# Edge stage: end-of-stage waits on the Activation queue, covering the zero fill of the far fragment rows

A Trainium2 kernel in raw Bass, reviewed for correctness before it was run.

## The reference

~~~python
import numpy as np
import jax
import jax.numpy as jnp
def _softmax(x, axis=-1):
    return jax.nn.softmax(x, axis=axis)
def _gelu(x):
    return jax.nn.gelu(x, approximate=True)
def _silu(x):
    return jax.nn.silu(x)
def _sigmoid(x):
    return jax.nn.sigmoid(x)
def _layernorm(x, axis=-1, eps=1e-05):
    m = jnp.mean(x, axis=axis, keepdims=True)
    v = jnp.var(x, axis=axis, keepdims=True)
    return (x - m) / jnp.sqrt(v + eps)
def _scatter_add(tgt, idx, src, axis=0):
    return tgt.at[idx].add(src)
def _segment_sum(src, seg, n):
    return jax.ops.segment_sum(src, seg, n)
kernel_name = 'mk_gps_d1_gnn_r8_47b6bc'
def setup_inputs(seed: int=0):
    np.random.seed(seed)
    _w = jnp.asarray
    def _rec_inputs():
        import jax
        import jax.numpy as jnp
        _gk = jax.random.key(seed)
        x = -0.0003713 + 1 * jax.random.normal(jax.random.fold_in(_gk, 1), (12500, 256), jnp.float32)
        _s = jax.random.randint(jax.random.fold_in(_gk, 2), (100000,), 0, 12500, jnp.int32)
        _d = jax.random.randint(jax.random.fold_in(_gk, 3), (100000,), 0, 12500, jnp.int32)
        _loop = jnp.arange(12500, dtype=jnp.int32)
        src = jnp.concatenate([_s, _d, _loop])
        dst = jnp.concatenate([_d, _s, _loop])
        _o = jnp.argsort(dst, stable=True)
        src = src[_o]
        dst = dst[_o]
        return (x, src, dst)
    x, src, dst = _rec_inputs()
    def _L0_gnn_setup():
        import jax, jax.numpy as jnp
        import numpy as np
        NEG_SLOPE = 0.2
        EPS = 1e-08
        N, E, IN_F, OUT_F, H = (6250, 100000, 256, 32, 8)
        key = jax.random.key(seed)
        k1, k2, k3, k4, k5 = jax.random.split(key, 5)
        x = jax.random.normal(k1, (N, IN_F), dtype=jnp.float32)
        edge_index = jax.random.randint(k2, (2, E), 0, N, dtype=jnp.int32)
        bw = float(np.sqrt(6.0 / (IN_F + OUT_F)))
        W = jax.random.uniform(k3, (H, IN_F, OUT_F), minval=-bw, maxval=bw, dtype=jnp.float32)
        ba = float(np.sqrt(6.0 / (OUT_F + 1)))
        a_src = jax.random.uniform(k4, (H, OUT_F), minval=-ba, maxval=ba, dtype=jnp.float32)
        a_dst = jax.random.uniform(k5, (H, OUT_F), minval=-ba, maxval=ba, dtype=jnp.float32)
        return {'x': x, 'edge_index': edge_index, 'W': W, 'a_src': a_src, 'a_dst': a_dst}
    _L0_gnn_all = _L0_gnn_setup()
    _L0_gnn_in = {k: v for k, v in _L0_gnn_all.items() if k in ('W', 'a_src', 'a_dst')}
    del _L0_gnn_all
    def _L0_mix_setup():
        import jax, jax.numpy as jnp
        import numpy as np
        DIM = 256
        HEADS = 4
        HEAD_DIM = DIM // HEADS
        MLP_HIDDEN = DIM * 3
        B, N = (8, 512)
        EPS = 1e-05
        def _layernorm(x, g, b):
            mu = jnp.mean(x, axis=-1, keepdims=True)
            var = jnp.mean(jnp.square(x - mu), axis=-1, keepdims=True)
            return (x - mu) * jax.lax.rsqrt(var + EPS) * g + b
        key = jax.random.key(seed)
        ks = jax.random.split(key, 8)
        s = 0.02
        return {'x': jax.random.normal(ks[0], (B, N, DIM), dtype=jnp.float32), 'w_qkv': jax.random.normal(ks[1], (DIM, 3 * DIM), dtype=jnp.float32) * s, 'b_qkv': jnp.zeros((3 * DIM,), dtype=jnp.float32), 'norm_g': jnp.ones((DIM,), dtype=jnp.float32), 'norm_b': jnp.zeros((DIM,), dtype=jnp.float32), 'w_fc1': jax.random.normal(ks[2], (DIM, MLP_HIDDEN), dtype=jnp.float32) * s, 'b_fc1': jnp.zeros((MLP_HIDDEN,), dtype=jnp.float32), 'w_fc2': jax.random.normal(ks[3], (MLP_HIDDEN, DIM), dtype=jnp.float32) * s, 'b_fc2': jnp.zeros((DIM,), dtype=jnp.float32)}
    _L0_mix_all = _L0_mix_setup()
    _L0_mix_in = {k: v for k, v in _L0_mix_all.items() if k in ('w_qkv', 'b_qkv', 'norm_g', 'norm_b', 'w_fc1', 'b_fc1', 'w_fc2', 'b_fc2')}
    del _L0_mix_all
    def _L0_ffn_setup():
        import jax, jax.numpy as jnp
        import numpy as np
        B, T, D, H, E = (16, 512, 256, 512, 8)
        key = jax.random.key(seed)
        ks = jax.random.split(key, 5)
        x = jax.random.normal(ks[0], (B, T, D), dtype=jnp.float32)
        gate_w = jax.random.normal(ks[1], (D, E), dtype=jnp.float32) * 0.02
        gate_b = jnp.zeros((E,), dtype=jnp.float32)
        W1 = jax.random.normal(ks[2], (E, D, H), dtype=jnp.float32) * 0.02
        b1 = jnp.zeros((E, H), dtype=jnp.float32)
        W2 = jax.random.normal(ks[3], (E, H, D), dtype=jnp.float32) * 0.02
        b2 = jnp.zeros((E, D), dtype=jnp.float32)
        return {'x': x, 'gate_w': gate_w, 'gate_b': gate_b, 'W1': W1, 'b1': b1, 'W2': W2, 'b2': b2}
    _L0_ffn_all = _L0_ffn_setup()
    _L0_ffn_in = {k: v for k, v in _L0_ffn_all.items() if k in ('gate_w', 'gate_b', 'W1', 'b1', 'W2', 'b2')}
    del _L0_ffn_all
    return {'x': x, 'src': src, 'dst': dst, 'L0_gnn_W': _L0_gnn_in['W'], 'L0_gnn_a_src': _L0_gnn_in['a_src'], 'L0_gnn_a_dst': _L0_gnn_in['a_dst'], 'L0_mix_w_qkv': _L0_mix_in['w_qkv'], 'L0_mix_b_qkv': _L0_mix_in['b_qkv'], 'L0_mix_norm_g': _L0_mix_in['norm_g'], 'L0_mix_norm_b': _L0_mix_in['norm_b'], 'L0_mix_w_fc1': _L0_mix_in['w_fc1'], 'L0_mix_b_fc1': _L0_mix_in['b_fc1'], 'L0_mix_w_fc2': _L0_mix_in['w_fc2'], 'L0_mix_b_fc2': _L0_mix_in['b_fc2'], 'L0_ffn_gate_w': _L0_ffn_in['gate_w'], 'L0_ffn_gate_b': _L0_ffn_in['gate_b'], 'L0_ffn_W1': _L0_ffn_in['W1'], 'L0_ffn_b1': _L0_ffn_in['b1'], 'L0_ffn_W2': _L0_ffn_in['W2'], 'L0_ffn_b2': _L0_ffn_in['b2']}
def reference(x, src, dst, L0_gnn_W, L0_gnn_a_src, L0_gnn_a_dst, L0_mix_w_qkv, L0_mix_b_qkv, L0_mix_norm_g, L0_mix_norm_b, L0_mix_w_fc1, L0_mix_b_fc1, L0_mix_w_fc2, L0_mix_b_fc2, L0_ffn_gate_w, L0_ffn_gate_b, L0_ffn_W1, L0_ffn_b1, L0_ffn_W2, L0_ffn_b2):
    import jax
    import jax.numpy as jnp
    def _L0_gnn_ref(x, edge_index, W, a_src, a_dst):
        import jax, jax.numpy as jnp
        import numpy as np
        NEG_SLOPE = 0.2
        EPS = 1e-08
        N, E, IN_F, OUT_F, H = (6250, 100000, 256, 32, 8)
        num_nodes = x.shape[0]
        src, dst = (edge_index[0], edge_index[1])
        h = jnp.einsum('ni,hif->hnf', x, W)
        s_src = jnp.einsum('hnf,hf->hn', h, a_src)
        s_dst = jnp.einsum('hnf,hf->hn', h, a_dst)
        ea = (s_src[:, src] + s_dst[:, dst]).T
        ea = jnp.where(ea > 0, ea, NEG_SLOPE * ea)
        m = jax.ops.segment_max(ea, dst, num_segments=num_nodes)
        ea = jnp.exp(ea - m[dst])
        s = jax.ops.segment_sum(ea, dst, num_segments=num_nodes)
        ea = ea / (s[dst] + EPS)
        hn = jnp.transpose(h, (1, 0, 2))
        wf = hn[src] * ea[:, :, None]
        out = jax.ops.segment_sum(wf, dst, num_segments=num_nodes)
        return out.reshape(num_nodes, -1)
    def _L0_mix_ref(x, w_qkv, b_qkv, norm_g, norm_b, w_fc1, b_fc1, w_fc2, b_fc2):
        import jax, jax.numpy as jnp
        import numpy as np
        DIM = 256
        HEADS = 4
        HEAD_DIM = DIM // HEADS
        MLP_HIDDEN = DIM * 3
        B, N = (8, 512)
        EPS = 1e-05
        def _layernorm(x, g, b):
            mu = jnp.mean(x, axis=-1, keepdims=True)
            var = jnp.mean(jnp.square(x - mu), axis=-1, keepdims=True)
            return (x - mu) * jax.lax.rsqrt(var + EPS) * g + b
        Bx, Nx, C = x.shape
        scale = HEAD_DIM ** (-0.5)
        qkv = (x @ w_qkv + b_qkv).reshape(Bx, Nx, 3, HEADS, HEAD_DIM)
        qkv = jnp.transpose(qkv, (2, 0, 3, 1, 4))
        q, k, v = (qkv[0], qkv[1], qkv[2])
        k = k * scale
        attn = jnp.einsum('bhnd,bhne->bhde', k, v)
        attn = jax.nn.softmax(attn, axis=-1)
        xf = jnp.einsum('bhde,bhne->bhnd', attn, q)
        xf = jnp.transpose(xf, (0, 2, 1, 3)).reshape(Bx, Nx, C)
        x = x + xf
        h = _layernorm(x, norm_g, norm_b)
        h = jax.nn.gelu(h @ w_fc1 + b_fc1, approximate=False) @ w_fc2 + b_fc2
        return x + h
    def _L0_ffn_ref(x, gate_w, gate_b, W1, b1, W2, b2):
        import jax, jax.numpy as jnp
        import numpy as np
        B, T, D, H, E = (16, 512, 256, 512, 8)
        Bb, Tt, Dd = x.shape
        Ee = gate_w.shape[1]
        xf = x.reshape(-1, Dd)
        N = xf.shape[0]
        logits = xf @ gate_w + gate_b
        probs = jax.nn.softmax(logits, axis=-1)
        top2_vals, top2_idx = jax.lax.top_k(probs, 2)
        cw = jnp.zeros((N, Ee), dtype=xf.dtype).at[jnp.arange(N)[:, None], top2_idx].add(top2_vals)
        def step(acc, params):
            w1, bb1, w2, bb2, we = params
            h = jax.nn.gelu(xf @ w1 + bb1, approximate=False)
            y = h @ w2 + bb2
            return (acc + we[:, None] * y, None)
        out, _ = jax.lax.scan(step, jnp.zeros_like(xf), (W1, b1, W2, b2, cw.T))
        return out.reshape(Bb, Tt, Dd)
    edge_index = jnp.stack([src, dst])
    xn = _layernorm(x, axis=-1)
    x = x + _L0_gnn_ref(xn, edge_index, L0_gnn_W, L0_gnn_a_src, L0_gnn_a_dst) + _L0_mix_ref(xn[None], L0_mix_w_qkv, L0_mix_b_qkv, L0_mix_norm_g, L0_mix_norm_b, L0_mix_w_fc1, L0_mix_b_fc1, L0_mix_w_fc2, L0_mix_b_fc2)[0]
    x = x + _L0_ffn_ref(_layernorm(x, axis=-1)[None], L0_ffn_gate_w, L0_ffn_gate_b, L0_ffn_W1, L0_ffn_b1, L0_ffn_W2, L0_ffn_b2)[0]
    return x
_drawn_inputs = setup_inputs
def setup_inputs(seed=0):
    import zlib
    import numpy as np
    out = dict(_drawn_inputs(seed))
    spreads = {'L0_mix_b_qkv': (0.0, 0.1),
     'L0_mix_norm_g': (1.0, 0.6),
     'L0_mix_norm_b': (0.0, 0.8),
     'L0_mix_b_fc1': (0.0, 0.584),
     'L0_mix_b_fc2': (0.0, 0.1),
     'L0_ffn_gate_b': (0.0, 0.8),
     'L0_ffn_b1': (0.0, 0.8),
     'L0_ffn_b2': (0.0, 0.667)}
    factors = {'L0_ffn_gate_w': 4.28, 'L0_ffn_W1': 6.075, 'L0_ffn_W2': 5.688}
    for name, (base, spread) in spreads.items():
        noise = np.random.default_rng([zlib.crc32(name.encode()), seed]).standard_normal(out[name].shape)
        drawn = base * np.exp(spread * noise) if base else spread * noise
        out[name] = jnp.asarray(drawn.astype(out[name].dtype))
    for name, factor in factors.items():
        out[name] = (out[name] * factor).astype(out[name].dtype)
    return out
~~~

## The kernel before

This version failed with a semaphore race:

~~~text
SemaphoreRace: The program ends on core 0 but no engine of the core is ordered after these semaphore increments. Wait for each on core 0 before the program ends (a plain Pool drain also waits for Pool's own DMAs):
  semaphore $123 frag_zeroed: Activation (I-36127) (incremented it to 32)
~~~

Parts that the change does not touch are left out, as marked.

~~~python
from itertools import chain
import numpy as np
import concourse.bass as bass
from concourse import mybir
F32 = mybir.dt.float32
I32 = mybir.dt.int32
BF16 = mybir.dt.bfloat16
ALU = mybir.AluOpType
ACT = mybir.ActivationFunctionType
AX = mybir.AxisListType.X
P = 128
BIG = 1.0e30
LN_EPS = 1e-5
SEG_EPS = 1e-8
SLOPE = 0.2
N_NODES = 12500
N_EDGES = 212500
D = 256
KD = D // P
TILES = -(-N_NODES // P)
N_PAD = TILES * P
ST = 4
SUPERS = [(s, min(ST, TILES - s)) for s in range(0, TILES, ST)]
NS = len(SUPERS)
GH, GF = 8, 32
ROW = D + 2 * GH
CB = 16
GROUPS = -(-N_EDGES // (P * CB))
BLOCKS = -(-GROUPS * CB // P)
CHUNKS = BLOCKS * P
NEAR = 32
FAR = CHUNKS * NEAR
FRAGS = FAR + N_NODES + 1 + P
NOT_WIDE = FRAGS - (P - NEAR)
MIX_HEADS, MIX_HD = 4, 64
MLP = 768
MT = MLP // P
MIX_STEPS, MLP_STEPS, MLP_GROUPS, MERGE_FROM = 2 * NS + 16, 15 * NS, 97, 98
WINDOWS = [(b, min(4, BLOCKS - b)) for b in range(0, BLOCKS, 4)]
MERGE_STEPS = 17
EXPERTS, HID = 8, 512
HT = HID // P
SENT = D + 4
SUB = 2
ET = SUB * P
NR = 3
NK = 8
NF, NH, W = 3, 3, 2 * ST
AHEAD, NI, NW, NB = 3, 3, 4, 5
NOUT = 6
NXB, NXN, NXG = 3, 3, 3
ROUTE_STEPS = 4
LAG, TURN_LAG, TURN_GAP = 7, 12, 7
ROUNDS = [list(range(k, min(k + 2, NS))) for k in range(0, NS, 2)]
R_FIRST = [SUPERS[ks[0]][0] for ks in ROUNDS]
R_TILES = [sum(SUPERS[k][1] for k in ks) for ks in ROUNDS]
FULL = [max(-(-(2 * P * (f + n) - EXPERTS * (ET - 1)) // ET), 0) for f, n in zip(R_FIRST, R_TILES)]
FULL[0], FULL[-1] = 0, (2 * N_PAD + EXPERTS * (ET - 1)) // ET
SLOTS = FULL[-1]
ROUND_OF = [r for r in range(len(ROUNDS)) for _ in range(FULL[r] - (FULL[r - 1] if r else 0))]
MOST = max(ROUND_OF.count(r) for r in range(len(ROUNDS)))
REGION = N_PAD + ET
ZERO_ROWS = EXPERTS * REGION
# ... lines 64 to 81 left out
class Sems:
    def __init__(self, nc):
# ... lines 84 to 91 left out
        self.a_w, self.a_x, self.a_xt, self.a_h = new("a_weights_in"), several("a_x_in", NXB), several("a_xt_out", NXB), several("a_h_out", NXB)
        self.wcat, self.a_zero = new("wcat_ready"), new("frag_zeroed")
        self.xn, self.xnt, self.xt, self.h, self.hr, self.gram = (new(n) for n in (
            "xn_ready", "xn_turned", "xt_copied", "h_done", "h_copied", "gram_done"))
# ... lines 96 to 127 left out
MEET = {1: 5, 2: 10}
# ... lines 129 to 162 left out
MOMENT_STEPS = 14
# ... lines 164 to 183 left out
class Bufs:
    def __init__(self, nc, a, out):
        self.a, self.out = a, out
        dram = lambda name, shape: nc.dram_tensor(name, shape, F32, kind="Internal").ap()
# ... lines 188 to 196 left out
        self.banks = [nc.alloc_psum_tensor(f"bank{i}", [P, 512], F32) for i in range(8)]
        A = nc.alloc_sbuf_tensor
# ... lines 199 to 289 left out
ZERO = 1024
ZERO_ROWS_OF = divmod((FRAGS - FAR) * ROW, ZERO)
X_PAIRS = [SUPERS[i:i + 2] for i in range(0, NS, 2)]
TURNS = [(a, min(4, 2 * BLOCKS - a)) for a in range(0, 2 * BLOCKS, 4)]
# ... lines 294 to 314 left out
SPANS = [[(0, 512), (512, 1024)], [(1024, 1536), (1536, CHUNKS)]]
# ... lines 316 to 415 left out
ID_STEP = 3
SPAN_STEPS = (14, 16)
# ... lines 418 to 566 left out
def zeros_scalar(a, S, B):
    n, rest = ZERO_ROWS_OF
    x, frag = B.a["x"].tensor, B.frag.tensor
    a.dma_start(bass.AP(frag, FAR * ROW + n * ZERO, [[rest, 1], [1, rest]]), bass.AP(x, N_NODES * D, [[rest, 1], [1, rest]])).then_inc(S.a_zero, 16)
    a.dma_start(bass.AP(frag, FAR * ROW, [[ZERO, n], [1, ZERO]]), bass.AP(x, N_NODES * D, [[0, n], [1, ZERO]])).then_inc(S.a_zero, 16)
def rows_in(k):
    b = k % NXB
# ... lines 574 to 735 left out
BANK_Y, BANK_H = (7, 5), (6, 5)
# ... lines 737 to 796 left out
            yield
        pe.wait_ge(S.m_g, MT * (k + 1))
        for i in range(0, n, 2):
            for j in range(2):
                for m in range(MT):
                    t = pe.matmul(bank[BANK_Y[i // 2]][:, j * D:(j + 1) * D], B.m_hid[:, m, (i + j) * P:(i + j + 1) * P], B.mw2[:, m, :],
                                  start=(m == 0), stop=(m == MT - 1))
            t.then_inc(S.m_f2, 1)
            yield
        yield from idle(2 - n // 2)
        yield
def mlp_vector(v, vec, S, B):
    bank = B.banks
    v.wait_ge(S.m_pre, 1)
    vec(v.tensor_tensor(B.mb1[:, :], B.mb1[:, :], bank[7][:, 0:MT], ALU.add))
    vec(v.tensor_scalar(B.mw1[:, 0, :], B.mw1[:, 0, :], B.gcol[:, 0, 0:1], None, ALU.mult))
    v.tensor_scalar(B.mw1[:, 1, :], B.mw1[:, 1, :], B.gcol[:, 0, 1:2], None, ALU.mult).then_inc(S.m_ready, 1)
    for k, (s, n) in enumerate(SUPERS):
        v.wait_ge(S.m_xs, 16 * (k + 1))
        vec(v.tensor_tensor(B.m_xs[:, 0:n, :], B.m_xs[:, 0:n, :], B.mb2[:, :].unsqueeze(1).to_broadcast([P, n, D]), ALU.add))
        for i in range(0, n, 2):
            yield
            v.wait_ge(S.m_q, pairs_to(k - 1) + i // 2 + 1)
            v.wait_ge(S.m_o, 16 * k)
            vec(v.tensor_tensor(B.m_x2[:, i:i + 2, :], bank[BANK_Y[i // 2]][:, :].rearrange("p (t d) -> p t d", t=2),
                                B.bqa[:, :].unsqueeze(1).to_broadcast([P, 2, D]), ALU.add))
        yield from idle(2 - n // 2)
        v.wait_ge(vec.sem, vec.n)
        for step, _ in enumerate(moments(v, vec, B.m_x2, B.m_st, n), 1):
            if step % 7 == 0:
                yield
        v.wait_ge(S.m_tp, 2 * k)
        normalize(v, vec, B.m_x2, B.m_hn, B.m_st, n, S.m_hn)
        yield
        yield
        yield from idle(MT)
        for i in range(0, n, 2):
            yield
            x2 = B.m_x2[:, i:i + 2, :]
            v.wait_ge(S.m_f2, pairs_to(k - 1) + i // 2 + 1)
            v.tensor_tensor(x2, bank[BANK_Y[i // 2]][:, :].rearrange("p (t d) -> p t d", t=2), x2, ALU.add).then_inc(S.m_y, 1)
        yield from idle(2 - n // 2)
        v.wait_ge(S.m_y, pairs_to(k))
        v.tensor_tensor(B.m_x2[:, 0:n, :], B.m_x2[:, 0:n, :], B.m_xs[:, 0:n, :], ALU.add).then_inc(S.m_x3, 1)
        yield
def mlp_scalar(a, S, B):
    for k, (s, n) in enumerate(SUPERS):
        yield from idle(5)
        a.wait_ge(S.m_f1, MT * k)
        for kk in range(KD):
            a.wait_ge(S.m_tp, 2 * k + kk + 1)
            a.activation(B.m_hnt[:, kk, 0:n * P], B.banks[BANK_Y[kk]][:, 0:n * P], ACT.Copy).then_inc(S.m_t, 1)
        yield
        for m in range(MT):
            a.wait_ge(S.m_f1, MT * k + m + 1)
            a.wait_ge(S.m_f2, pairs_to(k - 1))
            a.activation(B.m_hid[:, m, 0:n * P], B.banks[BANK_H[m % 2]][:, 0:n * P], ACT.Gelu, bias=B.mb1[:, m:m + 1]).then_inc(S.m_g, 1)
            yield
        yield from idle(3)
class Beside:
    def __init__(self, *stages):
        self.steps, self.done, self.of = chain(*stages), 0, 0
    def __call__(self):
        self.of += 1
        mixed = min(self.of, MIX_STEPS)
        due = mixed + min((self.of - mixed) * MLP_STEPS // (4 * MLP_GROUPS - MIX_STEPS), MLP_STEPS)
        merged = max(self.of - 4 * MERGE_FROM, 0) * MERGE_STEPS * (len(WINDOWS) - 1) // (4 * (GROUPS - MERGE_FROM))
        while self.done < due + merged:
            next(self.steps)
            self.done += 1
def edges_pool(p, S, B, groups):
    for k in groups:
        b = k % NR
        for j in range(CB):
            col = k * CB + j
            if k >= NR:
                p.wait_ge(S.sum, (k - NR) * CB + j + 1)
            p.indirect_dma_start(out=B.rows[b][:, j, :], out_offset=None, in_=B.table[:, :],
                                 in_offset=bass.IndirectOffsetOnAxis(ap=B.srcix[:, col:col + 1], axis=0)).then_inc(S.rows_in[b], 16)
def edge_ids(sp, S, B, k):
    b = k % NR
    if k >= NR:
        sp.wait_ge(S.flags, k - NR + 1)
    for j, of in enumerate((B.dst, B.src)):
        sp.dma_start(B.dsr[b][:, j, :], bass.AP(of.tensor, k * CB * P, [[P, CB], [0, GH], [1, P]])).then_inc(S.ds_in[b], 16)
def edges_sync(sp, S, B):
    beside = Beside(mix_sync(sp, S, B), mlp_sync(sp, S, B), merge_sync(sp, S, B))
    for k in range(GROUPS):
        if NR <= k + 2 < GROUPS:
            edge_ids(sp, S, B, k + 2)
        for _ in range(3):
            beside()
        b = k % 2
        sums = 16 * CB * (k // 2)
        is_wide = sp.value_load(B.anyfar[0:1, k:k + 1], min_val=0, max_val=1)
        with sp.If(is_wide > 0):
            sp.wait_ge(S.a_zero, 32)
            sp.wait_ge(S.ev, CB * (k + 1))
            for j in range(CB):
                at = sp.value_load(B.far[0:1, k * CB + j:k * CB + j + 1], min_val=FAR + NEAR, max_val=NOT_WIDE)
                sp.dma_start(B.frag[bass.ds(at, P - NEAR), :], B.fout[b][NEAR:P, j, :], cond=at < NOT_WIDE,
                             bounds_check="skip_entire_dma").then_inc(S.far[b], 16)
                sp.wait_ge(S.far[b], sums + 16 * (j + 1))
        with sp.Else():
            sp.sem_inc(S.far[b], 16 * CB)
        beside()
    for _ in beside.steps:
        pass
def edges_tensor(pe, S, B):
    beside = Beside(mix_tensor(pe, S, B), mlp_tensor(pe, S, B), merge_tensor(pe, S, B))
    def turn_scores(k):
        pe.wait_ge(S.sce, k + 1)
        pe.wait_ge(S.oh, 2 * k)
        pe.wait_ge(S.inb, k)
        pe.transpose(B.banks[0][:, 0:P], B.sc_e[k % 2][:, 0, :], B.ident[:, :])
        pe.transpose(B.banks[0][:, P:2 * P], B.sc_e[k % 2][:, 1, :], B.ident[:, :]).then_inc(S.tsc, 1)
    def turn_weights(k):
        pe.wait_ge(S.exp, k + 1)
        pe.wait_ge(S.fm, k + 1)
        pe.wait_ge(S.wgh, 4 * k)
        pe.transpose(B.banks[1][:, 0:P], B.wgt[:, :], B.ident[:, :])
        pe.transpose(B.banks[1][:, P:2 * P], B.fm[:, :], B.ident[:, :]).then_inc(S.tw, 1)
    def sums(k, q):
        pe.wait_ge(S.wgh, 4 * k + q + 1)
        pe.wait_ge(S.tail, k + 1)
        pe.wait_ge(S.oh, 2 * (k + 1))
        for j in range(q * CB // 4, (q + 1) * CB // 4):
            c = k * CB + j
            if c >= 3:
                pe.wait_ge(S.ev, c - 2)
            pe.matmul(B.banks[2 + c % 3][:, 0:ROW], B.onehot[k % 2][:, j, :], B.rows[k % NR][:, j, :], start=True,
                      stop=True).then_inc(S.sum, 1)
    turn_scores(0)
    turn_weights(0)
    for k in range(GROUPS):
        more = k + 1 < GROUPS
        if more:
            turn_scores(k + 1)
        sums(k, 0)
        beside()
        sums(k, 1)
        beside()
        if more:
            turn_weights(k + 1)
        sums(k, 2)
        beside()
        sums(k, 3)
        beside()
    for _ in beside.steps:
        pass
def edges_scalar(a, S, B):
    beside = Beside(mix_scalar(a, S, B), mlp_scalar(a, S, B), merge_scalar(a, S, B))
    def copy_scores(k):
        r, b = k % NR, k % 2
        a.wait_ge(S.rows_in[r], 16 * CB * (k // NR + 1))
        a.wait_ge(S.tsc, max(k - 1, 0))
        a.activation(B.sc_e[b][:, :, :].rearrange("p j (c h) -> p j c h", h=GH),
                     B.rows[r][:, :, D:ROW].rearrange("p c (j h) -> p j c h", h=GH), ACT.Copy).then_inc(S.sce, 1)
    def exp_scores(k):
        a.wait_ge(S.eav, k + 1)
        a.wait_ge(S.tw, k)
        a.activation(B.wgt[:, :], B.ea[:, :], ACT.Exp).then_inc(S.exp, 1)
    def copy_weights(k):
        r, b = k % NR, k % 2
        a.wait_ge(S.tw, k + 1)
        a.activation(B.rows[r][:, :, D:ROW].rearrange("p c (j h) -> p j c h", h=GH),
                     B.banks[1][:, 0:2 * P].rearrange("p (j c h) -> p j c h", j=2, h=GH), ACT.Copy).then_inc(S.tail, 1)
    def copy_sums(k, q):
        a.wait_ge(S.near[k % 2], 32 * (k // 2))
        a.wait_ge(S.far[k % 2], 16 * CB * (k // 2))
        for j in range(q * CB // 4, (q + 1) * CB // 4):
            c = k * CB + j
            a.wait_ge(S.sum, c + 1)
            a.activation(B.fout[k % 2][:, j, :], B.banks[2 + c % 3][:, 0:ROW], ACT.Copy).then_inc(S.ev, 1)
    copy_scores(0)
    exp_scores(0)
    copy_weights(0)
    copy_scores(1)
    for k in range(GROUPS):
        more = k + 1 < GROUPS
        copy_sums(k, 0)
        beside()
        copy_sums(k, 1)
        if more:
            exp_scores(k + 1)
        beside()
        if more:
            copy_weights(k + 1)
        copy_sums(k, 2)
        beside()
        copy_sums(k, 3)
        a.wait_ge(S.ev, CB * (k + 1))
        a.dma_start(B.frag[k * CB * NEAR:(k + 1) * CB * NEAR, :].rearrange("(c l) f -> l c f", l=NEAR),
                    B.fout[k % 2][0:NEAR, :, :]).then_inc(S.near[k % 2], 16)
        a.dma_start(B.last_d[k * CB:(k + 1) * CB, :], B.fout[k % 2][P - 1:P, :, :]).then_inc(S.near[k % 2], 16)
        if k + 2 < GROUPS:
            copy_scores(k + 2)
        beside()
    for _ in beside.steps:
        pass
    for b in range(2):
        a.wait_ge(S.near[b], 32 * (GROUPS // 2))
        a.wait_ge(S.far[b], 16 * CB * (GROUPS // 2))
def edges_vector(v, vec, S, B):
    beside = Beside(mix_vector(v, vec, S, B), mlp_vector(v, vec, S, B), merge_vector(v, vec, S, B))
    back = lambda x: x[:, ::-1]
    brk, neq, sdm, d1, d2, ea = B.brk, B.neq, B.sdm, B.d1, B.d2, B.ea
    def breaks(k):
        r = k % NR
        ds = B.dsr[r]
        v.wait_ge(S.ds_in[r], 32 * (k // NR + 1))
        vec(v.tensor_tensor(neq[:, 1:P], ds[:, 0, 1:P], ds[:, 0, 0:P - 1], ALU.not_equal))
        v.wait_ge(vec.sem, vec.n)
        vec(v.tensor_scalar(brk[:, :], neq[:, :], -BIG, None, ALU.mult))
        v.tensor_tensor(B.notself[:, :], ds[:, 0, :], ds[:, 1, :], ALU.not_equal).then_inc(S.flags, 1)
    def one_hot(k):
        b = k % 2
        v.wait_ge(S.inb, k + 1)
        v.wait_ge(S.sum, max(CB * (k - 1), 0))
        v.tensor_tensor(B.onehot[b][:, :, 0:P - 1], B.banks[0][:, 2 * P:3 * P - 1].unsqueeze(1).to_broadcast([P, CB, P - 1]),
                        B.loc[:, k * CB:(k + 1) * CB].unsqueeze(2).to_broadcast([P, CB, P - 1]), ALU.is_equal).then_inc(S.oh, 1)
        v.tensor_copy(B.onehot[b][:, :, P - 1], B.islast[:, k * CB:(k + 1) * CB]).then_inc(S.oh, 1)
    def edge_scores(k):
        v.wait_ge(S.flags, k + 1)
        v.wait_ge(S.tsc, k + 1)
        vec(v.scalar_tensor_tensor(out=sdm[:, :], in0=B.notself[:, :], scalar=-BIG, in1=B.banks[0][:, P:2 * P], op0=ALU.mult, op1=ALU.add))
        v.wait_ge(vec.sem, vec.n)
        vec(v.tensor_copy(sdm[:, 0:1], B.sdedge[:, 0, k:k + 1]))
        vec(v.tensor_copy(sdm[:, P - 1:P], B.sdedge[:, 1, k:k + 1]))
        v.wait_ge(vec.sem, vec.n)
        vec(v.tensor_tensor_scan(out=d1[:, :], data0=brk[:, 0:P], data1=sdm[:, :], initial=-BIG, op0=ALU.add, op1=ALU.max))
        v.wait_ge(vec.sem, vec.n)
        vec(v.tensor_tensor_scan(out=back(d2), data0=back(brk[:, 1:P + 1]), data1=back(d1), initial=-BIG, op0=ALU.add, op1=ALU.max))
        v.wait_ge(vec.sem, vec.n)
        v.wait_ge(S.exp, k)
        v.tensor_tensor(ea[:, :], d2[:, :], B.banks[0][:, 0:P], ALU.add).then_inc(S.inb, 1)
        v.wait_ge(S.inb, k + 1)
        vec(v.scalar_tensor_tensor(out=ea[:, :], in0=ea[:, :], scalar=SLOPE, in1=ea[:, :], op0=ALU.mult, op1=ALU.max))
        v.wait_ge(vec.sem, vec.n)
        vec(v.tensor_tensor_scan(out=d1[:, :], data0=brk[:, 0:P], data1=ea[:, :], initial=-BIG, op0=ALU.add, op1=ALU.max))
        v.wait_ge(vec.sem, vec.n)
        vec(v.tensor_tensor_scan(out=back(d2), data0=back(brk[:, 1:P + 1]), data1=back(d1), initial=-BIG, op0=ALU.add, op1=ALU.max))
        v.wait_ge(vec.sem, vec.n)
        v.tensor_tensor(ea[:, :], ea[:, :], d2[:, :], ALU.subtract).then_inc(S.eav, 1)
        v.wait_ge(S.tw, k)
        v.tensor_tensor(B.fm[:, :], d2[:, :], neq[:, 0:P], ALU.mult).then_inc(S.fm, 1)
    def weigh(k, q):
        r, b, n = k % NR, k % 2, CB // 4
        h = B.rows[r][:, q * n:(q + 1) * n, 0:D].rearrange("p c (h f) -> p c h f", f=GF)
        w = B.banks[1][:, q * n * GH:(q + 1) * n * GH].rearrange("p (c h) -> p c h", h=GH)
        v.wait_ge(S.tail, k + 1)
        v.tensor_tensor(h, h, w.unsqueeze(3).to_broadcast([P, n, GH, GF]), ALU.mult).then_inc(S.wgh, 1)
    breaks(0)
    edge_scores(0)
    one_hot(0)
    weigh(0, 0)
    weigh(0, 1)
    for k in range(GROUPS):
        more = k + 1 < GROUPS
        weigh(k, 2)
        weigh(k, 3)
        if more:
            breaks(k + 1)
            edge_scores(k + 1)
        beside()
        if more:
            one_hot(k + 1)
        beside()
        beside()
        if more:
            weigh(k + 1, 0)
            weigh(k + 1, 1)
        beside()
    for _ in beside.steps:
        pass
COLUMNS = [(h * P, (h + 1) * P) for h in range(KD)] + [(D, D + GH)]
BANK_H0, BANK_H1, BANK_T = 5, 6, 7
def merge_sync(sp, S, B):
    ends = B.frag[0:FAR].rearrange("(b c l) f -> l c b f", c=P, l=NEAR)[0]
    lasts = B.last_d.rearrange("(b c) f -> c b f", c=P)
    for w, (b0, m) in enumerate(WINDOWS):
        sp.wait_ge(S.m_o, 16 * NS)
        for b in range(2):
            sp.wait_ge(S.near[b], 32 * (b0 + m) * P // CB // 2)
        if w >= 2:
            sp.wait_ge(S.mg_out, 16 * (w - 1))
            sp.wait_ge(S.mg_lt, 3 * (w - 1))
        sp.dma_start(B.last[w % 2][:, 0:m, :], lasts[:, b0:b0 + m, :]).then_inc(S.mg_in, 16)
        sp.dma_start(B.first[w % 2][:, 0:m, :], ends[:, b0:b0 + m, :]).then_inc(S.mg_in, 16)
        yield from idle(MERGE_STEPS - 1)
        sp.wait_ge(S.mg_sum, 3 * (w + 1))
        sp.dma_start(ends[:, b0:b0 + m, :], B.first[w % 2][:, 0:m, :]).then_inc(S.mg_out, 16)
        yield
    sp.wait_ge(S.mg_out, 16 * len(WINDOWS))
def merge_tensor(pe, S, B):
    bk = B.banks
    for w, (b0, m) in enumerate(WINDOWS):
        last = B.last[w % 2]
        yield from idle(4)
        pe.wait_ge(S.mg_in, 32 * (w + 1))
        pe.wait_ge(S.mg_pt, 3 * w)
        for b in range(m):
            t = pe.transpose(bk[BANK_H0][0:GH, b * P:(b + 1) * P], last[:, b, D + GH:ROW], B.ident[:, :])
        t.then_inc(S.mg_mt, 1)
        yield from idle(3)
        pe.wait_ge(S.mg_scan, 2 * (w + 1))
        for i, of in enumerate((B.gp[:, 1:], B.Cm[:, :])):
            for b in range(m):
                t = pe.transpose(bk[BANK_H1][:, i * D + b * GH:i * D + (b + 1) * GH], of[:, b * P:(b + 1) * P], B.ident[0:GH, 0:GH])
        t.then_inc(S.mg_back, 1)
        yield from idle(3)
        for h, (lo, hi) in enumerate(COLUMNS[:KD]):
            if h == 0:
                pe.wait_ge(S.mg_exp, 4 * w + 1)
            else:
                pe.wait_ge(S.mg_wd, KD * w + 1)
            pe.matmul(bk[BANK_T][:, 0:m * P], B.headsel[:, lo:hi], B.alpha[:, 0:m * P], start=True, stop=True).then_inc(S.mg_ax, 1)
            pe.wait_ge(S.mg_lasts, w + 1)
            for b in range(m):
                t = pe.transpose(bk[(BANK_H0, BANK_H1)[h]][:, b * P:(b + 1) * P], last[:, b, lo:hi], B.ident[:, :])
            t.then_inc(S.mg_lt, 1)
            yield
        pe.wait_ge(S.mg_wd, KD * (w + 1))
        for b in range(m):
            t = pe.transpose(bk[BANK_T][0:GH, b * P:(b + 1) * P], last[:, b, D:D + GH], B.ident[:, :])
        t.then_inc(S.mg_lt, 1)
        yield from idle(3)
        for h, (lo, hi) in enumerate(COLUMNS):
            pe.wait_ge(S.mg_run, 3 * w + h + 1)
            for b in range(m):
                t = pe.transpose(bk[(BANK_H0, BANK_H1, BANK_T)[h]][:, b * (hi - lo):(b + 1) * (hi - lo)], B.run[h][:, b * P:(b + 1) * P],
                                 B.ident[0:hi - lo, 0:hi - lo])
            t.then_inc(S.mg_rt, 1)
        yield
        yield
def merge_scalar(a, S, B):
    for w, (b0, m) in enumerate(WINDOWS):
        yield from idle(7)
        a.wait_ge(S.mg_arg, 4 * w + 1)
        a.activation(B.alpha[:, 0:m * P], B.alpha[:, 0:m * P], ACT.Exp).then_inc(S.mg_exp, 1)
        yield
        yield
        for i, x in enumerate((B.beta, B.gamma, B.delta)):
            a.wait_ge(S.mg_arg, 4 * w + 2 + i)
            a.activation(x[:, 0:m, :], x[:, 0:m, :], ACT.Exp).then_inc(S.mg_exp, 1)
        yield
        yield
        for h in range(KD):
            j = KD * w + h
            a.wait_ge(S.mg_ax, j + 1)
            if w:
                a.wait_ge(S.mg_run, 3 * (w - 1) + h + 1)
            a.activation(B.mg_wide[h][:, 0:m * P], B.banks[BANK_T][:, 0:m * P], ACT.Copy).then_inc(S.mg_wd, 1)
            yield
        yield from idle(4)
def merge_vector(v, vec, S, B):
    bk, gp = B.banks, B.gp
    maxima = lambda x, m: x[:, 0:m, D + GH:ROW]
    for w, (b0, m) in enumerate(WINDOWS):
        first, last = B.first[w % 2], B.last[w % 2]
        c0, n = b0 * P, m * P
        df, dl = B.dfb[0:GH, c0:c0 + n], B.dlb[0:GH, c0:c0 + n]
        cont, alone = B.cont[:, 0:n], B.alone[:, 0:n]
        yield from idle(3)
        if w == 0:
            v.wait_ge(S.m_o, 16 * NS)
            vec(v.memset(cont[:, 0:1], 0.0))
            vec(v.tensor_tensor(cont[:, 1:], df[:, 1:], dl[:, 0:n - 1], ALU.is_equal))
        else:
            vec(v.tensor_tensor(cont, df, B.dlb[0:GH, c0 - 1:c0 + n - 1], ALU.is_equal))
        vec(v.tensor_tensor(alone, df, dl, ALU.is_equal))
        v.wait_ge(vec.sem, vec.n)
        vec(v.tensor_tensor(alone, alone, cont, ALU.mult))
        v.wait_ge(vec.sem, vec.n)
        vec(v.tensor_scalar(alone, alone, BIG, -BIG, ALU.mult, ALU.add))
        vec(v.tensor_scalar(cont, cont, BIG, -BIG, ALU.mult, ALU.add))
        for x, none in ((gp, -BIG), *((r, 0.0) for r in B.run)):
            if w == 0:
                vec(v.memset(x[:, 0:1], none))
            else:
                vec(v.tensor_copy(x[:, 0:1], x[:, 4 * P:4 * P + 1]))
        yield
        yield
        mL, Cm, alpha = B.mL[:, 0:n], B.Cm[:, 0:n], B.alpha[:, 0:n]
        v.wait_ge(S.mg_mt, w + 1)
        vec(v.tensor_copy(mL, bk[BANK_H0][0:GH, 0:n]))
        yield
        v.wait_ge(vec.sem, vec.n)
        v.tensor_tensor_scan(out=gp[:, 1:n + 1], data0=alone, data1=mL, initial=gp[:, 0:1], op0=ALU.add, op1=ALU.max).then_inc(S.mg_scan, 1)
        v.wait_ge(S.mg_scan, 2 * w + 1)
        v.tensor_tensor(Cm, gp[:, 0:n], cont, ALU.add).then_inc(S.mg_scan, 1)
        vec(v.tensor_tensor(alpha, gp[:, 0:n], gp[:, 1:n + 1], ALU.subtract))
        v.wait_ge(vec.sem, vec.n)
        v.tensor_tensor(alpha, alpha, alone, ALU.add).then_inc(S.mg_arg, 1)
        yield
        yield
        cG, cC, top_m, beta, gamma, delta = (x[:, 0:m, :] for x in (B.cG, B.cC, B.top_m, B.beta, B.gamma, B.delta))
        v.wait_ge(S.mg_back, w + 1)
        for i, to in enumerate((cG, cC)):
            vec(v.tensor_copy(to.rearrange("p b h -> p (b h)"), bk[BANK_H1][:, i * D:i * D + m * GH]))
        v.wait_ge(vec.sem, vec.n)
# ... lines 1198 to 1241 left out
MOMENTS = 4 * 2
NORM = MOMENTS + MOMENT_STEPS + 4
TURN = NORM + 2 + TURN_LAG
GATE = TURN + TURN_GAP + LAG
FRONT = GATE + 1
BOTH = FRONT + 18
PLAN = 6
SPREAD = 3
FIRST_ROUNDS = 2
GATES = 2 * P // EXPERTS
# ... lines 1252 to 1308 left out
E_CONSTS = 6
# ... lines 1310 to 1601 left out
BANK_IN, BANKS_H, BANKS_OUT = 4, (5, 6), (7, 2)
# ... lines 1603 to 1739 left out
EARLY = 4
# ... lines 1741 to 1805 left out
def build(nc, a, out):
    B, S = Bufs(nc, a, out), Sems(nc)
# ... lines 1808 to 1812 left out
_INS = ["x", "src", "dst", "L0_gnn_W", "L0_gnn_a_src", "L0_gnn_a_dst", "L0_mix_w_qkv", "L0_mix_b_qkv",
        "L0_mix_norm_g", "L0_mix_norm_b", "L0_mix_w_fc1", "L0_mix_b_fc1", "L0_mix_w_fc2", "L0_mix_b_fc2",
        "L0_ffn_gate_w", "L0_ffn_gate_b", "L0_ffn_W1", "L0_ffn_b1", "L0_ffn_W2", "L0_ffn_b2"]
def kernel(**inputs):
# ... lines 1817 to 1821 left out
    for name in _INS:
# ... lines 1823 to 1827 left out
        aps[name] = nc.dram_tensor(f"in_{name}", v.shape, mybir.dt.from_np(v.dtype), kind="ExternalInput").ap()
    out = nc.dram_tensor("out_0", (N_NODES, D), F32, kind="ExternalOutput").ap()
# ... lines 1830 to 1834 left out
~~~

## The change

The far rows of `B.frag` are zeroed early by two DMAs on the Activation queue, and only a group with a wide chunk needs that fill before it writes there. The SP engine therefore waits for the fill only inside its `If`. The change makes Activation also wait for the full count of the fill at the end of `edges_scalar`, beside its waits for the near and far fragment stores, so the fill is ordered before the program ends whichever branch SP takes.

~~~diff
--- before.py
+++ after.py
@@ -993,8 +993,9 @@
             copy_scores(k + 2)
         beside()
     for _ in beside.steps:
         pass
+    a.wait_ge(S.a_zero, 32)
     for b in range(2):
         a.wait_ge(S.near[b], 32 * (GROUPS // 2))
         a.wait_ge(S.far[b], 16 * CB * (GROUPS // 2))
 def edges_vector(v, vec, S, B):
~~~

## The check

The check is the build for the chip, then a run in the instruction-level simulator with its race detector on. The run must end, and the outputs must be finite and agree with the reference within bounds. The ways it can end:

A. it passes
B. a data race: two accesses to the same memory (SBUF, PSUM or DRAM) that nothing orders, a PSUM bank conflict among them
C. a semaphore race: a wait that different increments can meet, or an increment or clear that is not ordered with a wait and can change what the wait sees
D. deadlock or hang: instructions wait on each other for ever, whether the build finds the cycle, the simulator stops, or the run times out
E. NaN or inf turns up in an output or on the way
F. wrong values: finite, but they differ from the reference by more than the check allows
G. a read of memory that was never written or still holds another tile's data, or an access out of bounds
H. the build refuses the kernel: no space, an operand or instruction that the hardware rules do not allow, or a check of the builder such as low-precision accumulation
I. the chip stops the program with an error

## The review, before the run

**What failed before.** The only unconditional code on `S.a_zero` was its two increments in `zeros_scalar`. Its only shown wait, `sp.wait_ge(S.a_zero, 32)`, sits under `with sp.If(is_wide > 0)`.

The graph has 212500 edges sorted by destination over 12500 nodes, about 17 per node. A chunk of 128 edges therefore covers about 8 nodes, far below `NEAR = 32`. Every group should take `sp.Else()`, and no engine then waits. That matches the message, which lists `frag_zeroed` alone, at 32.

**Count on `a_zero`.** `ZERO_ROWS_OF` is `divmod(12629 * 272, 1024)` = (3354, 592). The remainder is not zero, so both DMAs are real. Each does `.then_inc(S.a_zero, 16)`, for a total of 32.

The new wait asks for 32, the full total. No partial mix of the two DMAs can meet it, and no third increment is shown. The DMA page of the Trainium skill says that only the full count means all data has landed, and this wait asks for exactly that.

**Deadlock.** The wait is harmless if `zeros_scalar` is issued before `edges_scalar` on the same queue. The call site is in an omitted part. The semaphore is created among the first-stage ones (`a_w`, `a_x`, `a_xt`, `a_h`). SP's wide path also needs the fill during the edge stage.

The DMAs read a padded tail of `x` and write DRAM; they need nothing that Activation issues later. When the new wait is reached, all 104 groups and every `beside` step have been issued, so no other engine needs Activation in the middle of a group.

**Neighbouring waits.** `GROUPS` = 104, so each buffer parity has 52 groups.
- `S.near[b]` gains 32 per group, and `32 * (GROUPS // 2)` is exact.
- `S.far[b]` gains 256 per group on both branches: 16 DMAs of 16, or `sem_inc(S.far[b], 16 * CB)`. `16 * CB * 52` is exact.

**Data order on `B.frag`.** The fill writes from row `FAR` up; near stores and the merge write below `FAR`, so they are disjoint. A wide store waits for the fill first and then for each earlier far store.

A later gather may name the whole of `frag`, and its code is not shown. The new wait can only add order for it, because Activation now leaves the edge stage after the fill as well as after the near and far stores. The earlier run reached the end-of-program check without a reported data race. The added wait removes no edge.

**Storage, shapes and PSUM.** No buffer, bank, access pattern or operand changes. A semaphore wait on Activation is a form used throughout the file, so the build has nothing new to refuse. The zero sources stay inside the padding if `x` is padded to `N_PAD`: 44 rows of 256 give 11264 elements against 1024 used. The earlier run executed these DMAs.

**Uninitialised reads and NaN.** The far region is still filled in full: 3354 × 1024 + 592 elements equals 12629 rows of 272. The timing of the fill is unchanged.

**Numerics.** No arithmetic changes. The earlier run stopped at the end-of-program check, so its report does not show that the outputs were compared. Attention merging, the MLP and top-2 routing are therefore unproven by that message. Routing near ties is the sensitive part, but nothing in the shown code points to an error.

**Least trusted place.** It is the later reader of `frag` rows from `FAR` up, together with the output comparison, since both lie outside the shown change. The wait itself closes the only increment that the tool named.

Chances: A 0.82, B 0.05, C 0.03, D 0.02, E 0.01, F 0.05, G 0.01, H 0.005, I 0.005.

Forecast: A.

## The result

The version passed the check. It also gave the right result on a Trainium2 chip.

## Why

**What was missing before.** The fill of the far rows raises `S.a_zero` twice, each time with `.then_inc(S.a_zero, 16)`. The only wait shown on it was `sp.wait_ge(S.a_zero, 32)`, inside `with sp.If(is_wide > 0):`. The tool reported that no engine was ordered after the increment to 32 when the program ended.

The likely reading is that SP took `sp.Else()` for every group. With 212500 sorted edges over 12500 nodes, a chunk of 128 edges covers about 8 nodes on average, against `NEAR = 32`. The average alone does not bound every chunk, but had a group taken the wide branch, SP would have passed its wait for 32. No count of branches is shown.

**Why the new line closes it.** `a.wait_ge(S.a_zero, 32)` stands after the group loop and after `for _ in beside.steps:`. It runs on every path, whatever SP reads from `B.anyfar`. It is on the queue that issues both fills, and the passing run shows that it is reached and met.

**The count.** `ZERO_ROWS_OF` is `divmod(12629 * 272, 1024)`, which is (3354, 592). Both DMAs therefore exist, and 16 + 16 = 32. A wait for 16 would have left the increment to 32 with nothing ordered after it. For two DMAs in flight on one semaphore, the DMA page of the Trainium skill warns that a smaller count can be met by a mix of partial completions. A wait above 32 could never be met, given only these two increments. Neither variant was run.

**The place.** A wait only in `sp.If` is what the failing version had; a wait only in `sp.Else()` would likewise depend on which branch the data selects. A wait on Activation ahead of the two `a.dma_start` calls of `zeros_scalar` would block the queue that has to issue them. Neither of these last two was run. At the end of `edges_scalar`, Activation has already issued its work for all 104 groups, so no group on another engine is held up by it.

**The waits next to it.** `GROUPS` is 104, so each buffer parity has 52 groups. `S.near[b]` gains 32 per group, 1664 in all, which equals `32 * (GROUPS // 2)`. `S.far[b]` gains 256 per group, either by 16 DMAs of 16 or by `sp.sem_inc(S.far[b], 16 * CB)`. That makes 13312, which equals `16 * CB * (GROUPS // 2)`. These two lines were already there, and the earlier message did not name their semaphores.

**Data on `B.frag`.** The fill starts at row `FAR`. The near stores write `k * CB * NEAR` up to at most `FAR`, so the two do not overlap. A wide store in SP's branch waits for the full fill before its first write. The change removes no wait, so it takes away no ordering that existed.

**What is not settled.** The earlier message does not show whether the outputs were compared in that run; the passing run shows that they agree now. If no group was wide, the wide branch, its conditional stores and its wait on the fill were not exercised with these inputs. How the far rows are read later is in lines left out above. Whether that reader needed the new order, or already had its own, is not shown.

## On a chip

A simulator pass does not fix when the fill's shares land on the chip's DMA engines, which finish independently according to the DMA page of the Trainium skill; the wait for the full 32 covers any such order. The run on a Trainium2 chip gave the right result, but for the wide branch on a chip nothing is shown.

## The review in hindsight

The forecast was right. The step that decided it was to set the two unconditional increments against a wait that "sits under `with sp.If(is_wide > 0)`", and then to check that the new wait asks for the full 16 + 16 = 32 on an unconditional path of the issuing queue.

One argument was thinner than it could have been. "Every group should take `sp.Else()`" was drawn from an average of about 8 nodes per chunk, which does not bound the widest chunk. The tool message was the stronger evidence: any group that took the wide branch would have made SP wait for 32, and the increment to 32 would then have had an engine ordered after it.

The review rightly kept apart what the earlier report named and what it left unproven, and gave the later reader of the far rows and the output comparison as the remaining risk. That comparison passed.

## What to carry to other kernels

When a semaphore is raised by DMAs on every run but waited on only inside a runtime branch, check the path that skips the branch: some engine must still be ordered after the increments before the program ends. Add the wait on an unconditional path, after the work that raises the semaphore has been issued, and ask for the full sum of all its DMAs. While those DMAs are in flight together, an intermediate count does not show which bytes have landed.
